# A change to a kernel

A Trainium2 kernel in Tile for eight cores. Each change is traced through the code before it is run; then its result is given, and at the end why.

## The inputs

From the reference program:

~~~python
kernel_name = 'mk_sandwich_d1_jaxref_r8_477394'
~~~

The reference program's inputs, by name, type and shape, before any split over the cores:

~~~text
L0_attn_x: bfloat16 [1, 2048, 256]
L0_attn_w_qkv: bfloat16 [256, 768]
L0_attn_w_o: bfloat16 [256, 256]
L0_ffn_ln_w: bfloat16 [256]
L0_ffn_ff_ln_w: bfloat16 [256]
L0_ffn_wq: bfloat16 [256, 2048]
L0_ffn_wk: bfloat16 [256, 512]
L0_ffn_wv: bfloat16 [256, 512]
L0_ffn_wo: bfloat16 [2048, 256]
L0_ffn_gate_w: bfloat16 [256, 8]
L0_ffn_w1: bfloat16 [8, 256, 896]
L0_ffn_w3: bfloat16 [8, 256, 896]
L0_ffn_w2: bfloat16 [8, 896, 256]
~~~

## The kernel

This version passes the check below. Parts that the changes do not touch are left out, as marked.

~~~python
import numpy as np
from contextlib import ExitStack
import concourse.bass as bass
import concourse.tile as tile
from concourse import mybir, masks
FP = mybir.dt.float32
BF = mybir.dt.bfloat16
HF = mybir.dt.float16
I32 = mybir.dt.int32
AF = mybir.ActivationFunctionType
OP = mybir.AluOpType
AX = mybir.AxisListType
GROUPS = [list(range(8))]
L1_SHIFT = -2.0
L1_MEAN, L1_HI = 2.0 ** -12, 1e9
L2_SHIFT = (-20.0, -65.0, -80.0)
L2_LO, L2_HI = 1e-30, 1e35
EPS = 1e-5
# ... lines 19 to 24 stand in the diff
    pos = (8 * np.arange(256)[None, :] + np.arange(8)[:, None]).astype(np.float32)
    inv1 = (1.0 / 10000.0 ** (np.arange(0, 16, 2, dtype=np.float32) / 16)).astype(np.float32)
    f1 = inv1[(np.arange(128) % 16) % 8]
    a1 = (pos[:, None, :] * f1[None, :, None]).astype(np.float32)
    t1 = np.stack([np.cos(a1), np.sin(a1)], axis=2)
    inv2 = (1000000.0 ** (-np.arange(0, 128, 2, dtype=np.float32) / 128)).astype(np.float32)
    f2 = inv2[np.arange(128) % 64]
    a2 = (pos[:, None, :] * f2[None, :, None]).astype(np.float32)
    sg = np.where(np.arange(128) < 64, 1.0, -1.0).astype(np.float32)[None, :, None]
    t2 = np.stack([np.cos(a2), np.sin(a2) * sg], axis=2)
    r = np.arange(128) // 16
    ik = np.arange(128) % 16
    m = np.zeros((8, 128, 4, 16), np.float32)
    for c in range(8):
        iq = np.arange(16)[None, :]
        ok = (ik[:, None] < iq) | ((ik[:, None] == iq) & (r[:, None] <= c))
        m[c] = np.where(ok, 0.0, -60000.0)[:, None, :]
    hm = (np.arange(128)[:, None] // 16 == np.arange(8)[None, :]).astype(np.float32)
    kg = (128 * np.arange(4)[:, None, None] + np.arange(8)[None, :, None] + 8 * np.arange(16)[None, None, :]).reshape(-1)
    kg = np.broadcast_to(kg, (128, 512))
# ... lines 45 to 56 stand in the diff
    hmd = nc.inline_tensor(hm, name="hm_tab")
    kgd = nc.inline_tensor(kg, name="key_tab")
    qgd = nc.inline_tensor(qg, name="query_tab")
    with ExitStack() as st:
        const = st.enter_context(tc.tile_pool(name="const", bufs=1))
        work = st.enter_context(tc.tile_pool(name="work", bufs=2))
        wpool = st.enter_context(tc.tile_pool(name="wts", bufs=NR))
        dram = st.enter_context(tc.tile_pool(name="dram", bufs=1, space=bass.MemoryType.DRAM))
        psA = st.enter_context(tc.tile_pool(name="psA", bufs=1, space=bass.MemoryType.PSUM))
        six = {}
        def banks(*pools):
            if "st" in six:
                six["st"].close()
            six["st"] = ExitStack()
            six["n"] = six.get("n", 0) + 1
            for (k, n) in pools:
                six[k] = six["st"].enter_context(tc.tile_pool(name=f"ps{k}{six['n']}", bufs=n,
# ... lines 74 to 80 stand in the diff
        def pS(shape, dt=FP, name="s"):
            return six["S"].tile(shape, dt, name=name, tag="S")
        def pG(shape, dt=FP, name="g"):
            return six["G"].tile(shape, dt, name=name, tag="G")
        def pY(shape, dt=FP, name="y"):
            return psA.tile(shape, dt, name=name, tag="y")
        K1r = [kt_([128, 8, 256], HF, f"K1r{t}") for t in range(2)]
        K2r = [kt_([128, 8, 512], HF, f"K2r{t}") for t in range(2)]
        V1h = [kt_([128, 8, 272], HF, f"V1h{t}") for t in range(2)]
        V2h = [kt_([128, 8, 512], HF, f"V2h{t}") for t in range(2)]
        oall = [dram.tile([128, 8, 256], BF, name="oall0"), kt_([128, 8, 256], BF, "oall1")]
        fgr = const.tile([128, 8, 2], HF, name="fgr")
        opened = ExitStack()
        cc = opened.enter_context(tc.collective(
            replica_groups=GROUPS, sems=13,
            shared_outs=[x[:] for x in K1r + K2r + V1h + V2h + oall + [fgr]]))
# ... lines 97 to 104 left out
        xo = kt_([128, 2, 256], BF, "xo")
        xv = ins["L0_attn_x"][0, :, :].rearrange("(t p c) d -> p t (c d)", p=128, c=8)
        nc.sync.dma_start(out=xo[:], in_=xv[:, :, bass.ds(pid * 256, 256)])
        wqkv = kt_([128, 2, 768], BF, "wqkv")
        nc.scalar.dma_start(out=wqkv[:], in_=ins["L0_attn_w_qkv"][:, :].rearrange("(k p) n -> p k n", p=128))
        rt1 = kt_([128, 2, 256], FP, "rt1")
        nc.sync.dma_start(out=rt1[:], in_=t1d[bass.ds(pid, 1), :, :].rearrange("o p (a i) -> p (o a) i", a=2))
        hmt = kt_([128, 8], FP, "hmt")
        nc.scalar.dma_start(out=hmt[:], in_=hmd[:, :])
        parity = kt_([128, 2], FP, "parity")
        nc.vector.tensor_reduce(out=parity[:], in_=hmt[:].rearrange("p (j two) -> p two j", two=2), axis=AX.X, op=OP.add)
        qx = [kt_([128, 2, 8, 128], HF, f"qx{t}") for t in range(2)]
        mask = kt_([128, 4, 16], HF, "mask")
        nc.sync.dma_start(out=mask[:], in_=mkd[bass.ds(pid, 1), :, :, :].rearrange("o p a i -> p (o a) i"))
        qgt = kt_([128, 8], FP, "qgt")
        nc.sync.dma_start(out=qgt[:], in_=qgd[bass.ds(pid, 1), :, :].rearrange("o p a -> p (o a)"))
        ident = kt_([128, 128], HF, "ident")
        masks.make_identity(nc, ident[:])
        identf = kt_([128, 128], FP, "identf")
        masks.make_identity(nc, identf[:])
        ones = kt_([128, 1], BF, "ones")
        nc.vector.memset(ones[:], 1.0)
# ... lines 127 to 136 left out
        def rsqrt_act(var_ap, nm):
# ... lines 138 to 140 left out
            nc.vector.reciprocal(r[:], t[:])
# ... lines 142 to 148 left out
        def transpose2(src, dst, pool, scale=None):
# ... lines 150 to 186 left out
        def proj1(t, col0, dst, behind=None, tag=None):
            if tag is None:
                pp = [p([128, 2, 128], FP, "pp") for p in (pS, pG)]
            else:
                pt = psA.tile([128, 2, 2, 128], FP, name="pp", tag=tag)
                pp = [pt[:, i, :, :] for i in range(2)]
# ... lines 193 to 199 left out
            ts = slice(t * 128, (t + 1) * 128)
# ... lines 201 to 206 left out
        qT1 = [kt_([128, 2, 128], HF, f"qT1{t}") for t in range(2)]
# ... lines 208 to 217 left out
        kT1, vaugs = [], []
        VPAT = "R (k i) f -> S (R i) k f"
        K1h = []
        def load_k1(t):
            K1 = kt_([128, 2, 8, 8, 16], HF, f"K1h{t}")
            K1h.append(K1)
            arrive(t, K1r[t][:])
            for m in range(2):
                c = nc.vector.tensor_copy(K1[:, m, :, :, :].rearrange("p k r i -> p r k i"),
                                          K1r[t][:, :, m * 128:(m + 1) * 128].rearrange("p r (k i) -> p r k i", i=16))
            return c
        for t in range(2):
            vaug = kt_([128, 16, 17], HF, f"vaug{t}")
            nc.vector.memset(vaug[:, :, 16:17], 1.0)
            kT = kt_([128, 256], HF, f"kT1{t}")
            kT1.append(kT)
            c = proj1(t, 256, kT[:].rearrange("p (m i) -> p m i", m=2), hold[0] if t else None, "y" if t else None)
            bcast(t, K1r[t][:], kT[:], "R p f -> S p R f")
            pv = pS([128, 256], FP, "pv")
            for k in range(2):
                nc.tensor.matmul(pv[:], lhsT=xnT[t][:, k, :], rhs=wqkv[:, k, 512:768], start=(k == 0), stop=(k == 1))
            nc.scalar.copy(vaug[:, :, 0:16], pv[:].rearrange("p (h d) -> p h d", d=16))
            vaugs.append(vaug)
            bcast(2 + t, V1h[t][:], vaug[:].rearrange("p h c -> p (h c)"), VPAT)
            if t == 0:
                proj1(t, 0, qT1[t][:], c)
                q0 = expand_q(0)
                with tc.issue_after(q0.ins):
                    hold = [load_k1(0)]
        wu = pG([128, 512], FP, "wu")
        for i in range(5):
            nc.tensor.matmul(wu[:], lhsT=xnT[1][:, 0, :], rhs=wrot[:, 0, :], start=True, stop=True)
        proj1(1, 0, qT1[1][:], c, "acc")
        expand_q(1)
        arrive(2, V1h[0][:])
        load_k1(1)
        arrive(3, V1h[1][:])
        thr = kt_([128, 2], FP, "thr")
        nc.gpsimd.tensor_scalar(thr[:], qgt[:].rearrange("p (t c) -> p t c", c=4)[:, :, 0], 1.0, L1_MEAN, OP.add, OP.mult)
        def wload(d, i):
            tc.add_manual_dep(nc.sync.dma_start(out=d, in_=i).ins, hold[0].ins.name,
                              mybir.DependencyInfo(mybir.DependencyClass.Sync, mybir.DependencyReason.DATA),
                              reason="behind an exchange of keys")
        wo1 = kt_([128, 2, 256], BF, "wo1")
        wload(wo1[:], ins["L0_attn_w_o"][:, :].rearrange("(k p) n -> p k n", p=128))
        rt2 = kt_([128, 2, 256], HF, "rt2")
        wload(rt2[:], t2d[bass.ds(pid, 1), :, :].rearrange("o p (a i) -> p (o a) i", a=2))
        lnw = kt_([128, 2], BF, "lnw")
        ffw = kt_([128, 2], BF, "ffw")
        with nc.allow_non_contiguous_dma(reason="tiny"):
            wload(lnw[:], ins["L0_ffn_ln_w"][:].rearrange("(k p) -> p k", p=128))
            wload(ffw[:], ins["L0_ffn_ff_ln_w"][:].rearrange("(k p) -> p k", p=128))
        wk2 = kt_([128, 2, 512], BF, "wk2")
        wq2 = kt_([128, 2, 2048], BF, "wq2")
        def load_qk2(dst, key, c):
            sg_ = work.tile([128, 2, 512], BF, name="wstage")
            wload(sg_[:], ins[key][:, c * 512:(c + 1) * 512].rearrange("(k p) n -> p k n", p=128))
# ... lines 275 to 279 left out
        load_qk2(wq2, "L0_ffn_wq", 0)
        wv2 = kt_([128, 2, 512], BF, "wv2")
        wload(wv2[:], ins["L0_ffn_wv"][:, :].rearrange("(k p) n -> p k n", p=128))
        gw = kt_([128, 2, 8], BF, "gw")
        wload(gw[:], ins["L0_ffn_gate_w"][:, :].rearrange("(k p) n -> p k n", p=128))
        lnf = kt_([128, 2], FP, "lnf")
        nc.vector.tensor_scalar(lnf[:], lnw[:], (1.0 + EPS) ** -0.5, None, OP.mult)
        fff = kt_([128, 2], FP, "fff")
# ... lines 288 to 299 stand in the diff
            W[e] = (ab[:, 0, :, :], ab[:, 1, :, :], c)
        Ss, Ps = {}, {}
        def steps(n, qk, ex, av, ahead=3, lag=1):
            for i in range(min(ahead, n)):
                q = qk(i)
                if i == 0:
                    yield q
            for i in range(n):
# ... lines 308 to 312 left out
                yield q
            for i in range(max(0, n - lag), n):
                av(i)
        def some(g, n):
            for _ in range(n):
                q = next(g)
            return q
        def rest(g):
            for _ in g:
                pass
# ... lines 323 to 345 left out
        def att1(t):
            O = []
            chunks = [(kt, m) for kt in range(8 * (t + 1)) for m in range(2)]
            last = 8 * (t + 1) - 1
            def qk(n):
                kt, m = chunks[n]
                q0 = q_lo(t, kt)
                S = pS([128, 8, 128], FP, "S1")
                diag = kt >= 8 * t
                for h0 in (0, 4):
                    q = nc.tensor.matmul(S[:, h0:h0 + 4, q0:128],
                                         lhsT=K1h[kt // 8][:, m, kt % 8, :, :].rearrange("p r i -> p (r i)"),
                                         rhs=qx[t][:, m, h0:h0 + 4, q0:128], start=True, stop=not diag,
                                         skip_group_check=True)
                    if diag:
                        nc.tensor.matmul(S[:, h0:h0 + 4, q0:q0 + 16], lhsT=ident[:], rhs=mask[:], start=False, stop=True,
# ... lines 362 to 370 left out
            def av(n):
                kt, m = chunks[n]
                P = Ps.pop((t, n))
                if n == 0:
                    O.append(psA.tile([128, 16, 17], FP, name="o1", tag="acc"))
# ... lines 376 to 380 left out
        kgt = kt_([128, 512], HF, "kgt")
        def safe_rows(lhsT, kchunk, scale, qg4, av, l_out):
            def scores(c):
                S = pS([128, 512], FP, "Sx")
                nc.tensor.matmul(S[:], lhsT=lhsT, rhs=kchunk(c), start=True, stop=True)
                sm = work.tile([128, 512], FP, name="sm", tag="wstage")
                nc.vector.tensor_scalar(sm[:], kgt[:], qg4[:, c:c + 1], -1e30, OP.is_gt, OP.mult)
                nc.vector.tensor_tensor(sm[:], sm[:], S[:], OP.add)
                return sm
            mx = work.tile([128, 4], FP, name="mx")
            for c in range(4):
                nc.vector.reduce_max(out=mx[:, c:c + 1], in_=scores(c)[:], axis=AX.X)
            nm = work.tile([128, 1], FP, name="nm")
            nc.vector.reduce_max(out=nm[:], in_=mx[:], axis=AX.X)
            nc.vector.tensor_scalar(nm[:], nm[:], -scale, None, OP.mult)
            l4 = work.tile([128, 4], FP, name="l4")
            for c in range(4):
                P = Pring[2 * c][:].rearrange("p h q -> p (h q)")
                nc.scalar.activation(P, scores(c)[:], AF.Exp, scale=scale, bias=nm[:], accum_out=l4[:, c:c + 1])
                pt = pS([128, 4, 128], HF, "ptx")
                for kt in range(4):
                    nc.tensor.transpose(pt[:, kt, :], P[:, kt * 128:(kt + 1) * 128], ident[:])
                PT = Pring[2 * c + 1][:]
                nc.vector.tensor_copy(PT, pt[:])
                for kt in range(4):
                    av(c * 4 + kt, PT[:, kt, :])
            nc.vector.reduce_sum(out=l_out, in_=l4[:], axis=AX.X)
# ... lines 408 to 414 left out
        xp = kt_([128, 2, 256], FP, "xp")
# ... lines 416 to 419 left out
        K2h = [None, None]
        QT = [None, None]
# ... lines 422 to 431 left out
        def rope4(dst, w, h0, hT, t, on_act, pool):
# ... lines 433 to 443 left out
            ts = slice(t * 128, (t + 1) * 128)
# ... lines 445 to 449 left out
        def chain(t, O, on_act, pool, safe=None):
            if safe is not None:
                at = safe
            else:
                l = O[:, :, 16]
                rl = work.tile([128, 16], FP, name="rl1")
                nc.vector.reciprocal(rl[:], l)
                at = work.tile([128, 256], HF, name="at")
# ... lines 458 to 482 left out
            last = rope4(kT2[:], wk2, 0, hT, t, on_act, pool)
# ... lines 484 to 500 left out
        def rope_q(t, g, on_act, pool):
            return rope4(QT[t][:, 4 * g:4 * g + 4, :], wq2, 4 * g, hTs[t], t, on_act, pool)
# ... lines 503 to 513 left out
        scale2 = 1.0 / float(np.sqrt(128.0))
        held = []
        def wo_add(t, g, OT, rl, leave=False):
            for j in range(2):
                pw = (pS if t else pG)([128, 2, 256], FP, "pw")
                for h in range(2):
                    nc.tensor.matmul(pw[:, h, :], lhsT=OT[:, 2 * j + h, :], rhs=wo2[:, 4 * g + 2 * j + h, :],
                                     start=True, stop=True)
                for h in range(2):
                    def add(j=j, h=h, pw=pw):
                        nc.vector.scalar_tensor_tensor(xp[:, t, :], pw[:, h, :], rl[:, 2 * j + h:2 * j + h + 1],
                                                       xp[:, t, :], OP.mult, OP.add)
                    if leave and j:
                        held.append((0, add))
                    else:
                        add()
        def att2(t):
# ... lines 531 to 534 left out
            def qk(n):
                g, kt = divmod(n, nk)
                q0 = q_lo(t, kt)
                S = pS([128, 4, 128], FP, "S2")
# ... lines 539 to 548 left out
            def ex(n):
# ... lines 550 to 552 left out
                S = Ss.pop(n)
                cuts = [(0, 16, 0), (16, 128, 1)] if t == 0 and kt == 0 else [(q0, 128, t + 1)]
                for (a0, a1, i) in cuts:
                    nc.scalar.activation(P[:, :, a0:a1], S[:, :, a0:a1], AF.Exp, scale=scale2, bias=L2_SHIFT[i])
                Ps[n] = P
                if t == 0:
                    a = acc.setdefault(g, [])
                    if g in (0, 3) or kt < 3:
                        a.append(P)
                    elif kt == 3:
                        p2, a[2] = a[2], work.tile([128, 4, 128], BF, name="aP")
                        nc.gpsimd.memset(a[2][:, :, 0:32], 0.0)
                        nc.gpsimd.tensor_copy(a[2][:, :, 32:48], p2[:, :, 32:48])
                        nc.gpsimd.tensor_tensor(a[2][:, :, 48:128], p2[:, :, 48:128], P[:, :, 48:128], OP.add)
                    else:
                        nc.gpsimd.tensor_tensor(a[2][:, :, q0:128], a[2][:, :, q0:128], P[:, :, q0:128], OP.add)
                    return
                if kt == 0:
                    acc[g] = [work.tile([128, 4, 128], BF, name="aL", tag="wstage"), None, P]
                a = acc[g]
                if kt == 1:
                    nc.vector.tensor_tensor(a[0][:, :, q0:128], a[2][:, :, q0:128], P[:, :, q0:128], OP.add)
                    if q0:
                        nc.vector.tensor_copy(a[0][:, :, 0:q0], a[2][:, :, 0:q0])
                elif kt in pool_kt:
                    if kt == pool_kt[0]:
                        a[2] = P
                    elif kt == pool_kt[1]:
                        a[1] = work.tile([128, 4, 128], BF, name="aP")
# ... lines 582 to 585 left out
                        nc.gpsimd.tensor_tensor(a[1][:, :, q0:128], a[2][:, :, q0:128], P[:, :, q0:128], OP.add)
                    else:
                        nc.gpsimd.tensor_tensor(a[1][:, :, q0:128], a[1][:, :, q0:128], P[:, :, q0:128], OP.add)
                elif kt > 1:
                    nc.vector.tensor_tensor(a[0][:, :, q0:128], a[0][:, :, q0:128], P[:, :, q0:128], OP.add)
            def av(n):
                g, kt = divmod(n, nk)
                q0 = q_lo(t, kt)
                if kt == 0:
                    O2[g] = psA.tile([128, 4, 128], FP, name="o2", tag=("y", "acc")[g % 2])
                P = Ps.pop(n)
                nc.tensor.matmul(O2[g][:, :, q0:128], lhsT=V2h[kt // 8][:, kt % 8, g * 128:(g + 1) * 128],
# ... lines 598 to 600 left out
                elif n == 4 * nk - 1:
                    finish(g)
            def finish(g):
                OT = work.tile([128, 4, 128], BF, name="OT")
                nc.scalar.copy(OT[:], O2[g][:])
                pl = pS([128, 4], FP, "pl")[:]
                for h in range(4):
                    parts = acc[g] if t == 0 else acc[g][:2]
                    for (i, a) in enumerate(parts):
                        nc.tensor.matmul(pl[:, h:h + 1], lhsT=a[:, h, :], rhs=ones[:], start=(i == 0),
                                         stop=(i == len(parts) - 1))
                rl = work.tile([128, 4], FP, name="rl2")
                nc.vector.reciprocal(rl[:], pl)
                ge = work.tile([128, 4], FP, name="ge")
                nc.vector.tensor_scalar(ge[:], pl, L2_LO, None, OP.is_ge)
                nc.vector.scalar_tensor_tensor(okl[:, t, 4 * g:4 * g + 4], pl, L2_HI, ge[:], OP.is_le, OP.mult)
                wo_add(t, g, OT, rl, t == 1 and g == 3)
            return steps(4 * nk, qk, ex, av)
# ... lines 619 to 624 stand in the diff
            ms = work.tile([128, 1], FP, name="ms2")
            nc.vector.scalar_tensor_tensor(ms[:], mve[:, 0:1], mve[:, 0:1], mve[:, 1:2], OP.mult, OP.add)
            r, pw = rsqrt(ms[:], "e", EPS, True)
# ... lines 628 to 633 stand in the diff
            htf = work.tile([128, 2, 128], FP, name="htf", bufs=1)
            for k in range(2):
                nc.scalar.activation(htb[:, k, t, :], p[:, k, :], AF.Copy, scale=fff[:, k:k + 1])
                nc.vector.tensor_scalar(htf[:, k, :], p[:, k, :], fff[:, k:k + 1], None, OP.mult)
            yield
            pg = pool([128, 8], FP, "pg")
            for k in range(2):
                nc.tensor.matmul(pg[:], lhsT=htf[:, k, :], rhs=gwf[:, k, :], start=(k == 0), stop=(k == 1))
            lg = work.tile([128, 8], FP, name="lg")
            nc.vector.tensor_copy(lg[:], pg[:])
            top = work.tile([128, 8], FP, name="top")
            nc.vector.max(out=top[:], in_=lg[:])
            th = work.tile([128, 1], FP, name="th")
            nc.vector.tensor_tensor(th[:], top[:, 0:1], top[:, 1:2], OP.subtract)
            nc.scalar.activation(th[:], th[:], AF.Tanh, scale=0.5)
            g2 = work.tile([128, 1], FP, name="g2")
            nc.vector.tensor_scalar(g2[:], th[:], -0.5, 0.5, OP.mult, OP.add)
            s1 = work.tile([128, 8], FP, name="s1")
            nc.vector.tensor_scalar(s1[:], lg[:], top[:, 0:1], th[:], OP.is_ge, OP.mult)
            s2 = work.tile([128, 8], FP, name="s2")
# ... lines 654 to 659 stand in the diff
        def moe_steps(items, pool, ahead, silu, nxt, left=None):
            fch = [(e, ts, f0, min(2 // len(ts), 7 - f0)) for (e, ts) in items for f0 in range(0, 7, 2 // len(ts))]
            Y = {}
            late0 = []
            if left is None:
                held[:], late0 = [], held[:]
            late = [(LATE0 + i, add) for (i, (_, add)) in enumerate(late0)]
            def gu(n):
                e, ts, f0, nf = fch[n]
                p = pool([128, 2, 256], FP, "gu")
                w = 128 * len(ts)
                for a in range(2):
                    for f in range(nf):
# ... lines 673 to 679 stand in the diff
            def act(n):
                e, ts, f0, nf = fch[n]
                p = Ss.pop(n)
                w = 128 * len(ts) * nf
                sg = work.tile([128, 256], BF, name="sg" if silu else "sgt", bufs=3 if silu else 2)
                if silu:
                    nc.scalar.activation(sg[:, 0:w], p[:, 0, 0:w], AF.Silu)
                else:
                    th = work.tile([128, 256], FP, name="tg", tag="rp", bufs=2)
                    nc.scalar.activation(th[:, 0:w], p[:, 0, 0:w], AF.Tanh, scale=0.5)
                    nc.vector.scalar_tensor_tensor(sg[:, 0:w], th[:, 0:w], 1.0, p[:, 0, 0:w], OP.add, OP.mult)
                ac = work.tile([128, 256], BF, name="ac", bufs=3)
                c = nc.vector.tensor_tensor(ac[:, 0:w], p[:, 1, 0:w], sg[:, 0:w], OP.mult)
                Ps[n] = ac
                if late and n >= late[0][0]:
                    with ExitStack() as es:
                        if late0:
                            late0.pop()
                            es.enter_context(tc.issue_after(c.ins))
                        late.pop(0)[1]()
            def down(n):
                e, ts, f0, nf = fch[n]
                ac = Ps.pop(n)
                for (i, t) in enumerate(ts):
                    if f0 == 0:
                        Y[e, t] = psA.tile([128, 256], FP, name="ye", tag=("y", "acc")[(i + turn[0]) % 2])
                    for f in range(nf):
# ... lines 707 to 713 stand in the diff
                                                           xp[:, t, :], OP.mult, OP.add)
                        late.append((n + 4, add))
                if f0 + nf == 7:
                    nxt(e)
            yield from steps(len(fch), gu, act, down, ahead=ahead)
            if left is None:
                for (_, add) in late:
                    add()
            else:
                left += late
        ob = kt_([128, 2, 256], BF, "ob")
        def final_ln(t):
            mvf = work.tile([128, 2], FP, name="mvf")
            bn(xp[:, t, :], mvf[:])
            r = rsqrt_act(mvf[:, 1:2], "f") if t else rsqrt(mvf[:, 1:2], "f")
            yf = work.tile([128, 256], FP, name="yf", tag="rp")
            nc.vector.tensor_scalar(yf[:], xp[:, t, :], mvf[:, 0:1], None, OP.subtract)
            nc.vector.scalar_tensor_tensor(ob[:, t, :], yf[:], r[:], x1[:, t, :], OP.mult, OP.add)
        ch = chain(0, O1[0], False, pY)
        next(ch)
        for c in range(1, 4):
            with tc.issue_after(hold[1].ins):
                load_qk2(wq2, "L0_ffn_wq", c)
        with tc.issue_after(some(a1, 7).ins):
            next(ch)
        with tc.issue_after(some(a1, 1).ins):
            rest(ch)
        for g in range(4):
            rope_q(0, g, False, pY)
        some(a1, 22)
# ... lines 744 to 746 left out
        next(a2)
        rest(a1)
        banks(("S", 4), ("G", 2))
        ch = chain(1, O1b[0], True, pG)
        next(ch)
        with tc.issue_after(some(a2, 14).ins):
            next(ch)
        with tc.issue_after(some(a2, 2).ins):
            rest(ch)
        load_kv2(1)
        for e in range(NR):
            load_expert(e)
        rope_q(1, 0, True, pG)
        rest(a2)
        ro = route(0, pG)
        with tc.issue_after(next(ro).ins):
            order_k2(1, range(2, 4), nc.gpsimd)
        a2 = att2(1)
        some(a2, 7)
        with tc.issue_after(hold[0].ins):
            q1 = rope_q(1, 1, True, pG)
        with tc.issue_after(some(a2, 11).ins), tc.issue_after(q1.ins):
            next(ro)
        with tc.issue_after(some(a2, 4).ins):
            rest(ro)
        some(a2, 3)
        rope_q(1, 2, True, pG)
        some(a2, 16)
        rope_q(1, 3, True, pG)
        rest(a2)
# ... lines 777 to 784 stand in the diff
        ro = route(1, pG)
        next(ro)
        with tc.issue_after(some(mo, 4 - LATE0).ins):
            next(ro)
# ... lines 789 to 818 stand in the diff
                              in_=oall[1][p0:p1])
        opened.close()
        def gather(dst, src, pattern="R p f -> S p R f"):
            with tc.collective(replica_groups=GROUPS, sems=1, shared_outs=[dst]) as c:
                n = c.remote_dma_broadcast_einops(dst, src, remote_sem=c.sems[0], repeat=pattern,
                                                   sizes={"k": 8} if "k" in pattern else None)
                c.wait_inc(c.sems[0], n, acquire=[dst])
        kall = dram.tile([128, 8, 512], HF, name="kall")
        kall1 = dram.tile([128, 8, 256], HF, name="kall1")
        def safe_kv2(t, kT2, v2):
            gather(kall[:], kT2[:].rearrange("p g i -> p (g i)"))
            gather(V2h[t][:], v2[:], VPAT)
            K2 = kt_([128, 4, 8, 8, 16], HF, f"K2h{t}")
            for g in range(4):
                for kt in range(8):
# ... lines 834 to 903 stand in the diff
~~~

## The check

Each version is built for the chip and then run in the instruction-level simulator with its race detector on. The run must end, and the outputs must be finite and agree with the reference within bounds. A version can fail by a data race, a semaphore race, a deadlock, NaN or inf, wrong values, a read of memory that it has not written, or a refusal by the build. The simulator fills memory that was never written with NaN and refuses most reads of bytes that still belong to an earlier tile. Tile gives a tile its slot at its first write; tiles of one tag take their slots in the order in which the code first writes them, while other ready work may be reordered; a deadlock over slots is found when the kernel is built. The race detector takes semaphore waits and drains, with what follows from them, as order. Queue order serves between TensorE's matmuls and transposes, except in the row-tile case below; on another engine it does not order a compute instruction's write after an earlier compute instruction's read, whatever the distance. It also counts as data races, when nothing orders them, two engines on one PSUM bank and 32-partition quadrant, reads included; two matmuls from different row tiles of one tiling mode into one bank and quadrant; and two Pool instructions in which different Q7 cores both read or both write the same 16 partitions, the cores being counted from each operand's start partition. A wait on an engine's compute instruction covers its earlier compute instructions. Most reads of SBUF or PSUM bytes last written under another tensor's name are refused, padding included.

## Change 1, to the kernel above

~~~diff
--- before.py
+++ after.py
@@ -19,6 +19,7 @@
 LATE0 = 0
 PIECES = ((9, 0, 32), (11, 32, 80), (12, 80, 128))
 NR = 4
+SP, CAP = 4, 128
 def input_shard_spec():
     return {}
 def _tables():
@@ -45,12 +46,15 @@
     qg = (8 * (np.arange(128)[None, :, None, None] + 128 * np.arange(2)[None, None, :, None])
           + np.arange(8)[:, None, None, None] - 512 * np.arange(4)[None, None, None, :]).reshape(8, 128, 8)
     c_ = np.ascontiguousarray
-    return (c_(t1.reshape(8, 128, 512).astype(np.float32)), c_(t2.reshape(8, 128, 512).astype(np.float16)),
+    tri = np.stack([np.triu(np.ones((128, 128)), 1), np.ones((128, 128)),
+                    np.broadcast_to(np.arange(128) - 1000.0, (128, 128))], axis=1)
+    return (c_(tri.astype(np.float16)), c_(t1.reshape(8, 128, 512).astype(np.float32)), c_(t2.reshape(8, 128, 512).astype(np.float16)),
             c_(m.astype(np.float16)), c_(hm), c_(kg.astype(np.float16)), c_(qg.astype(np.float32)))
 def kernel(tc, ins, outs):
     nc = tc.nc
     out = outs[0]
-    t1, t2, mk, hm, kg, qg = _tables()
+    tri_, t1, t2, mk, hm, kg, qg = _tables()
+    trid = nc.inline_tensor(tri_, name="place_tab")
     t1d = nc.inline_tensor(t1, name="rope1_tab")
     t2d = nc.inline_tensor(t2, name="rope2_tab")
     mkd = nc.inline_tensor(mk, name="mask_tab")
@@ -74,7 +78,7 @@
                                                               space=bass.MemoryType.PSUM))
         banks(("S", 4), ("G", 2))
         st.callback(lambda: six["st"].close())
-        TAG = dict(K1r0="kr", K1r1="kr1", wo2="kr", K1h0="kh0", K2h1="kh0",
+        TAG = dict(w13x="K2r1", w2x="K2r0", perm="P4", yes="P4", sps="qx1", permw="P5", permT="P6", hg="P7", K1r0="kr", K1r1="kr1", wo2="kr", K1h0="kh0", K2h1="kh0",
                    kgt="kr1", kT21="kT20", v21="v20", qx0="qx0", qx1="qx1", QT1="qx0", wqkv="QT0", wrot="wv2", rt1="wk2")
         def kt_(shape, dt, name):
             return const.tile(shape, dt, name=name, tag=TAG.get(name, name))
@@ -288,12 +292,18 @@
         nc.vector.tensor_copy(fff[:], ffw[:])
         gwf = kt_([128, 2, 8], FP, "gwf")
         nc.vector.tensor_copy(gwf[:], gw[:])
+        tri = kt_([128, 3, 128], HF, "tri")
+        wload(tri[:], trid[:, :, :])
         wo2 = kt_([128, 16, 256], BF, "wo2")
         wload(wo2[:], ins["L0_ffn_wo"][:, :].rearrange("(k p) n -> p k n", p=128))
         W = {}
-        def load_expert(e):
-            ab = wpool.tile([128, 2, 2, 896], BF, name="w13")
-            c = wpool.tile([128, 7, 256], BF, name="w2")
+        def load_expert(e, extra=False):
+            if extra:
+                ab = kt_([128, 2, 2, 896], BF, "w13x")
+                c = kt_([128, 7, 256], BF, "w2x")
+            else:
+                ab = wpool.tile([128, 2, 2, 896], BF, name="w13")
+                c = wpool.tile([128, 7, 256], BF, name="w2")
             wload(ab[:, 0, :, :], ins["L0_ffn_w1"][e, :, :].rearrange("(k p) n -> p k n", p=128))
             wload(ab[:, 1, :, :], ins["L0_ffn_w3"][e, :, :].rearrange("(k p) n -> p k n", p=128))
             wload(c[:], ins["L0_ffn_w2"][e, :, :].rearrange("(k p) n -> p k n", p=128))
@@ -619,6 +629,7 @@
         htb = kt_([128, 2, 2, 128], BF, "htb")
         we = kt_([128, 2, 8], FP, "we")
         weh = kt_([128, 2, 8], FP, "weh")
+        hnb = kt_([128, 2, 256], HF, "hnb")
         def route(t, pool):
             mve = work.tile([128, 2], FP, name="mve")
             bn(xp[:, t, :], mve[:])
@@ -628,6 +639,7 @@
             yield pw
             hn = work.tile([128, 256], FP, name="hn", bufs=1)
             nc.vector.tensor_scalar(hn[:], xp[:, t, :], r[:], None, OP.mult)
+            nc.gpsimd.tensor_copy(hnb[:, t, :], hn[:])
             p = pool([128, 2, 128], FP, "tpf")
             for k in range(2):
                 nc.tensor.transpose(p[:, k, :], hn[:, k * 128:(k + 1) * 128], identf[:])
@@ -654,6 +666,53 @@
             nc.vector.tensor_scalar(s2[:], lg[:], top[:, 1:2], g2[:], OP.is_ge, OP.mult)
             nc.vector.tensor_tensor(we[:, t, :], s1[:], s2[:], OP.add)
             nc.vector.tensor_scalar(weh[:, t, :], we[:, t, :], 0.5, None, OP.mult)
+        sparse = {}
+        def place(pool, fg):
+            n = 8 - SP
+            m = work.tile([128, 2, n], HF, name="mh")
+            nc.vector.tensor_scalar(m[:], we[:, :, SP:], 0.0, None, OP.is_gt)
+            pp = pool([128, 3, n], FP, "pos")
+            for (i, a, t, first, last) in ((0, 0, 0, True, True), (1, 1, 0, True, False), (1, 0, 1, False, True),
+                                           (2, 1, 0, True, False), (2, 1, 1, False, True)):
+                q = nc.tensor.matmul(pp[:, i, :], lhsT=tri[:, a, :], rhs=m[:, t, :], start=first, stop=last)
+            ps = work.tile([128, 2, n], FP, name="place")
+            nc.vector.scalar_tensor_tensor(ps[:], m[:], -1000.0, pp[:, 0:2, :], OP.mult, OP.add)
+            perm = kt_([128, 2, n, 128], HF, "perm")
+            pw = kt_([128, 2, n, 128], HF, "permw")
+            for t in range(2):
+                for e in range(n):
+                    nc.vector.tensor_scalar(perm[:, t, e, :], tri[:, 2, :], ps[:, t, e:e + 1], None, OP.is_equal)
+            mx = work.tile([128, 1], FP, name="mx")
+            nc.vector.tensor_reduce(out=mx[:], in_=pp[:, 2, :], axis=AX.X, op=OP.max)
+            nc.vector.tensor_scalar(fg, mx[:], CAP + 0.5, None, OP.is_le)
+            yield q
+            hg = kt_([128, 2, n, 128], BF, "hg")
+            for k in range(2):
+                ph = pool([128, n * 128], FP, "hgp")
+                for t in range(2):
+                    nc.tensor.matmul(ph[:], lhsT=hnb[:, t, k * 128:(k + 1) * 128],
+                                     rhs=perm[:, t, :, :].rearrange("p e s -> p (e s)"), start=(t == 0), stop=(t == 1))
+                nc.scalar.activation(hg[:, k, :, :].rearrange("p e s -> p (e s)"), ph[:], AF.Copy, scale=fff[:, k:k + 1])
+            for t in range(2):
+                for e in range(n):
+                    nc.gpsimd.tensor_scalar(pw[:, t, e, :], perm[:, t, e, :], we[:, t, SP + e:SP + e + 1], None, OP.mult)
+            sparse["hg"] = hg
+            sparse["y"] = kt_([128, n, 256], BF, "yes")
+            yield
+            pT = kt_([128, 2, n, 128], BF, "permT")
+            for t in range(2):
+                pt = pool([128, n, 128], HF, "pTp")
+                for e in range(n):
+                    nc.tensor.transpose(pt[:, e, :], pw[:, t, e, :], ident[:])
+                nc.scalar.copy(pT[:, t, :, :], pt[:])
+            sparse["pT"] = pT
+        def spread(t, pool):
+            a = pool([128, 256], FP, "sum")
+            for e in range(8 - SP):
+                nc.tensor.matmul(a[:], lhsT=sparse["pT"][:, t, e, :], rhs=sparse["y"][:, e, :], start=(e == 0),
+                                 stop=(e == 7 - SP))
+            nc.scalar.copy(sps[:, t, :], a[:])
+            nc.vector.tensor_tensor(xp[:, t, :], a[:], xp[:, t, :], OP.add)
         turn = [0]
         def moe(*a):
             rest(moe_steps(*a))
@@ -673,7 +732,8 @@
                         for k in range(2):
                             q = nc.tensor.matmul(p[:, a, f * w:(f + 1) * w],
                                              lhsT=W[e][a][:, k, (f0 + f) * 128:(f0 + f + 1) * 128],
-                                             rhs=htb[:, k, ts[0]:ts[-1] + 1, :].rearrange("p t q -> p (t q)"),
+                                             rhs=sparse["hg"][:, k, e - SP, :] if ts[0] == 2 else
+                                             htb[:, k, ts[0]:ts[-1] + 1, :].rearrange("p t q -> p (t q)"),
                                              start=(k == 0), stop=(k == 1))
                 Ss[n] = p
                 return q
@@ -707,7 +767,10 @@
                         c = (f * len(ts) + i) * 128
                         nc.tensor.matmul(Y[e, t][:], lhsT=ac[:, c:c + 128], rhs=W[e][2][:, f0 + f, :],
                                          start=(f0 + f == 0), stop=(f0 + f == 6))
-                    if f0 + nf == 7:
+                    if f0 + nf == 7 and t == 2:
+                        turn[0] += 1
+                        nc.scalar.copy(sparse["y"][:, e - SP, :], Y[e, t][:])
+                    elif f0 + nf == 7:
                         turn[0] += 1
                         def add(e=e, t=t):
                             nc.vector.scalar_tensor_tensor(xp[:, t, :], Y[e, t][:], (we if silu else weh)[:, t, e:e + 1],
@@ -777,8 +840,12 @@
         def load_next(e):
             if e + NR < 8:
                 load_expert(e + NR)
+        def load_on(e):
+            if e < 3:
+                load_expert(e + 5)
         def keep(e):
             pass
+        load_expert(4, True)
         moe([(0, (0,))], pG, 2, False, keep, held)
         mo = moe_steps([(e, (0,)) for e in range(1, 4)], pS, 3, True, keep)
         some(mo, 1 + LATE0 + 3)
@@ -789,30 +856,43 @@
         with tc.issue_after(some(mo, 2).ins):
             rest(ro)
         rest(mo)
+        fg = kt_([128, 2], HF, "fg")
+        sps = kt_([128, 2, 256], FP, "sps")
+        mo = moe_steps([(0, (1,)), (1, (1,)), (2, (1,)), (4, (2,)), (5, (2,)), (6, (2,)), (7, (2,)), (3, (1,))], pS, 3, True,
+                       load_on)
+        pl = place(pG, fg[:, 1:2])
+        with tc.issue_after(some(mo, 2).ins):
+            next(pl)
+        with tc.issue_after(some(mo, 5).ins):
+            next(pl)
         okm = work.tile([128, 1], FP, name="okm")
         nc.vector.tensor_reduce(out=okm[:], in_=okl[:].rearrange("p t h -> p (t h)"), axis=AX.X, op=OP.min)
-        fg = kt_([128, 2], HF, "fg")
-        nc.vector.tensor_copy(fg[:], okm[:].to_broadcast([128, 2]))
+        nc.vector.tensor_copy(fg[:, 0:1], okm[:])
         bcast(10, fgr[:], fg[:], "R p f -> S p R f")
-        moe([(e, (1,)) for e in range(4)], pS, 3, True, load_next)
-        moe([(e, (0, 1)) for e in range(4, 5)] + [(e, (0,)) for e in range(5, 8)], pS, 3, True, keep)
+        some(mo, 9)
+        rest(pl)
+        some(mo, 15)
+        spread(0, pG)
         final_ln(0)
         bcast(8, oall[0][:], ob[:, 0, :], "R p f -> S p R f")
+        spread(1, pG)
         def store(t, eng):
             eng.dma_start(out=out[0, t * 1024:(t + 1) * 1024, :].rearrange("(p c) d -> p c d", c=8), in_=oall[t][:])
         arrive(8, oall[0][:])
         store(0, nc.sync)
-        moe([(e, (1,)) for e in range(5, 8)], pS, 3, True, keep)
+        rest(mo)
         final_ln(1)
         for (i, p0, p1) in PIECES:
             bcast(i, oall[1][p0:p1], ob[p0:p1, 1, :], "R p f -> S p R f")
         arrive(10, fgr[:])
-        okb = work.tile([128, 1], BF, name="okb")
-        nc.vector.tensor_reduce(out=okb[:], in_=fgr[:].rearrange("p r f -> p (r f)"), axis=AX.X, op=OP.min)
-        pk = pG([1, 1], FP, "pk")
-        nc.tensor.matmul(pk[:], lhsT=okb[:], rhs=ones[:], start=True, stop=True)
+        okb = work.tile([128, 2], BF, name="okb")
+        nc.vector.tensor_reduce(out=okb[:], in_=fgr[:].rearrange("p r f -> p f r"), axis=AX.X, op=OP.min)
+        pk = pG([1, 2], FP, "pk")
+        nc.tensor.matmul(pk[:], lhsT=ones[:], rhs=okb[:], start=True, stop=True)
+        ok2 = kt_([1, 2], FP, "ok2")
+        nc.vector.tensor_scalar(ok2[:], pk[:], 127.5, None, OP.is_ge)
         ok = kt_([1, 1], I32, "ok")
-        nc.vector.tensor_scalar(ok[:], pk[:], 127.5, None, OP.is_ge)
+        nc.vector.scalar_tensor_tensor(ok[:], ok2[:, 0:1], 2.0, ok2[:, 1:2], OP.mult, OP.add)
         for (i, p0, p1) in PIECES:
             arrive(i, oall[1][p0:p1])
             nc.sync.dma_start(out=out[0, 1024 + 8 * p0:1024 + 8 * p1, :].rearrange("(p c) d -> p c d", c=8),
@@ -834,70 +914,81 @@
                     c0 = g * 128 + kt * 16
                     nc.sync.dma_start(out=K2[:, g, kt, :, :], in_=kall[:, :, c0:c0 + 16])
             K2h[t] = K2
-        okv = nc.values_load(ok[0:1, 0:1], min_val=0, max_val=1)
-        with tc.If(okv < 1):
-            nc.sync.dma_start(out=kgt[:], in_=kgd[:, :])
-            K1h = []
-            for t in range(2):
-                gather(kall1[:], kT1[t][:])
-                gather(V1h[t][:], vaugs[t][:].rearrange("p h c -> p (h c)"), VPAT)
-                K1 = kt_([128, 2, 8, 8, 16], HF, f"K1h{t}")
-                for m in range(2):
-                    for kt in range(8):
-                        c0 = m * 128 + kt * 16
-                        nc.sync.dma_start(out=K1[:, m, kt, :, :], in_=kall1[:, :, c0:c0 + 16])
-                K1h.append(K1)
-            ats = []
-            for t in range(2):
-                q = const.tile([128, 2, 8, 128], HF, name="qxs", tag="qx0")
-                for m in range(2):
-                    for h in range(8):
-                        nc.vector.tensor_scalar(q[:, m, h, :], qT1[t][:, m, :], hmt[:, h:h + 1], None, OP.mult)
-                at = work.tile([128, 256], HF, name="at")
-                with tc.For_i(0, 2) as m, tc.For_i(0, 8) as h8:
-                    v1x = work.tile([128, 16, 16], HF, name="v1x", bufs=1)
-                    k1x = const.tile([128, 2048], HF, name="k1x", tag="QT0")
-                    for hf in range(2):
-                        nc.vector.tensor_copy(v1x[:, hf * 8:(hf + 1) * 8, :],
-                                              V1h[hf][:, :, bass.ds(h8 * 17 + m * 136, 16)])
-                        nc.vector.tensor_copy(k1x[:, hf * 1024:(hf + 1) * 1024],
-                                              K1h[hf][:].rearrange("p m k r i -> p (m k r i)")[:, bass.ds(m * 1024, 1024)])
-                    ob_ = psA.tile([128, 16], FP, name="osx", tag="y")
-                    q1 = work.tile([128, 128], HF, name="q1x", bufs=1)
-                    nc.vector.tensor_copy(q1[:], q[:].rearrange("p m h q -> p (m h q)")[:, bass.ds(m * 1024 + h8 * 128, 128)])
-                    def avx(kt, PT, ob_=ob_):
-                        nc.tensor.matmul(ob_[:], lhsT=PT, rhs=v1x[:, kt, :], start=(kt == 0), stop=(kt == 15))
-                    lx = work.tile([128, 1], FP, name="lx")
-                    safe_rows(q1[:], lambda c: k1x[:, c * 512:(c + 1) * 512], 0.25, qgt[:, 4 * t:4 * t + 4], avx, lx[:])
-                    nc.vector.reciprocal(lx[:], lx[:])
-                    nc.vector.tensor_scalar(at[:, bass.ds(m * 128 + h8 * 16, 16)], ob_[:], lx[:], None, OP.mult)
-                ats.append(at)
-            for t in range(2):
-                rest(chain(t, None, False, pG, ats[t]))
-                for g in range(4):
-                    rope_q(t, g, False, pG)
-            for t in range(2):
-                for g in range(4):
-                    lx = work.tile([128, 4], FP, name="lx2")
-                    OT = work.tile([128, 4, 128], BF, name="OT")
-                    for j in range(4):
-                        ob_ = psA.tile([128, 128], FP, name="osx", tag="y")
-                        def avx(kt, PT, ob_=ob_, g=g):
-                            nc.tensor.matmul(ob_[:], lhsT=V2h[kt // 8][:, kt % 8, g * 128:(g + 1) * 128], rhs=PT,
-                                             start=(kt == 0), stop=(kt == 15))
-                        def kch(c, g=g):
-                            return K2h[c // 2][:, g, :, :, :].rearrange("p k r i -> p (k r i)")[
-                                :, (c % 2) * 512:(c % 2 + 1) * 512]
-                        safe_rows(QT[t][:, 4 * g + j, :], kch, scale2, qgt[:, 4 * t:4 * t + 4], avx, lx[:, j:j + 1])
-                        nc.vector.tensor_copy(OT[:, j, :], ob_[:])
-                    rl = work.tile([128, 4], FP, name="rl2")
-                    nc.vector.reciprocal(rl[:], lx[:])
-                    wo_add(t, g, OT, rl)
-                rest(route(t, pS))
-            for e in range(NR):
-                load_expert(e)
-            moe([(e, (0, 1)) for e in range(8)], pS, 3, True, load_next)
-            for t in range(2):
-                final_ln(t)
-                gather(oall[t][:], ob[:, t, :])
-                store(t, nc.sync)
+        okv = nc.values_load(ok[0:1, 0:1], min_val=0, max_val=3)
+        with tc.If(okv < 3):
+            with tc.If(okv > 1):
+                for t in range(2):
+                    nc.vector.tensor_tensor(xp[:, t, :], xp[:, t, :], sps[:, t, :], OP.subtract)
+                for e in range(SP, 8):
+                    load_expert(e)
+                moe([(e, (0, 1)) for e in range(SP, 8)], pS, 3, True, keep)
+                for t in range(2):
+                    final_ln(t)
+                    gather(oall[t][:], ob[:, t, :])
+                    store(t, nc.sync)
+            with tc.If(okv < 2):
+                nc.sync.dma_start(out=kgt[:], in_=kgd[:, :])
+                K1h = []
+                for t in range(2):
+                    gather(kall1[:], kT1[t][:])
+                    gather(V1h[t][:], vaugs[t][:].rearrange("p h c -> p (h c)"), VPAT)
+                    K1 = kt_([128, 2, 8, 8, 16], HF, f"K1h{t}")
+                    for m in range(2):
+                        for kt in range(8):
+                            c0 = m * 128 + kt * 16
+                            nc.sync.dma_start(out=K1[:, m, kt, :, :], in_=kall1[:, :, c0:c0 + 16])
+                    K1h.append(K1)
+                ats = []
+                for t in range(2):
+                    q = const.tile([128, 2, 8, 128], HF, name="qxs", tag="qx0")
+                    for m in range(2):
+                        for h in range(8):
+                            nc.vector.tensor_scalar(q[:, m, h, :], qT1[t][:, m, :], hmt[:, h:h + 1], None, OP.mult)
+                    at = work.tile([128, 256], HF, name="at")
+                    with tc.For_i(0, 2) as m, tc.For_i(0, 8) as h8:
+                        v1x = work.tile([128, 16, 16], HF, name="v1x", bufs=1)
+                        k1x = const.tile([128, 2048], HF, name="k1x", tag="QT0")
+                        for hf in range(2):
+                            nc.vector.tensor_copy(v1x[:, hf * 8:(hf + 1) * 8, :],
+                                                  V1h[hf][:, :, bass.ds(h8 * 17 + m * 136, 16)])
+                            nc.vector.tensor_copy(k1x[:, hf * 1024:(hf + 1) * 1024],
+                                                  K1h[hf][:].rearrange("p m k r i -> p (m k r i)")[:, bass.ds(m * 1024, 1024)])
+                        ob_ = psA.tile([128, 16], FP, name="osx", tag="y")
+                        q1 = work.tile([128, 128], HF, name="q1x", bufs=1)
+                        nc.vector.tensor_copy(q1[:], q[:].rearrange("p m h q -> p (m h q)")[:, bass.ds(m * 1024 + h8 * 128, 128)])
+                        def avx(kt, PT, ob_=ob_):
+                            nc.tensor.matmul(ob_[:], lhsT=PT, rhs=v1x[:, kt, :], start=(kt == 0), stop=(kt == 15))
+                        lx = work.tile([128, 1], FP, name="lx")
+                        safe_rows(q1[:], lambda c: k1x[:, c * 512:(c + 1) * 512], 0.25, qgt[:, 4 * t:4 * t + 4], avx, lx[:])
+                        nc.vector.reciprocal(lx[:], lx[:])
+                        nc.vector.tensor_scalar(at[:, bass.ds(m * 128 + h8 * 16, 16)], ob_[:], lx[:], None, OP.mult)
+                    ats.append(at)
+                for t in range(2):
+                    rest(chain(t, None, False, pG, ats[t]))
+                    for g in range(4):
+                        rope_q(t, g, False, pG)
+                for t in range(2):
+                    for g in range(4):
+                        lx = work.tile([128, 4], FP, name="lx2")
+                        OT = work.tile([128, 4, 128], BF, name="OT")
+                        for j in range(4):
+                            ob_ = psA.tile([128, 128], FP, name="osx", tag="y")
+                            def avx(kt, PT, ob_=ob_, g=g):
+                                nc.tensor.matmul(ob_[:], lhsT=V2h[kt // 8][:, kt % 8, g * 128:(g + 1) * 128], rhs=PT,
+                                                 start=(kt == 0), stop=(kt == 15))
+                            def kch(c, g=g):
+                                return K2h[c // 2][:, g, :, :, :].rearrange("p k r i -> p (k r i)")[
+                                    :, (c % 2) * 512:(c % 2 + 1) * 512]
+                            safe_rows(QT[t][:, 4 * g + j, :], kch, scale2, qgt[:, 4 * t:4 * t + 4], avx, lx[:, j:j + 1])
+                            nc.vector.tensor_copy(OT[:, j, :], ob_[:])
+                        rl = work.tile([128, 4], FP, name="rl2")
+                        nc.vector.reciprocal(rl[:], lx[:])
+                        wo_add(t, g, OT, rl)
+                    rest(route(t, pS))
+                for e in range(NR):
+                    load_expert(e)
+                moe([(e, (0, 1)) for e in range(8)], pS, 3, True, load_next)
+                for t in range(2):
+                    final_ln(t)
+                    gather(oall[t][:], ob[:, t, :])
+                    store(t, nc.sync)
~~~

### Trace

1. The hunks, in order.
- Constants: `SP, CAP = 4, 128`.
- `_tables` returns a `tri` table (128, 3, 128) as fp16, and `trid` is its inline tensor.
- `TAG`: `w13x` goes to `K2r1`, `w2x` to `K2r0`, `perm` and `yes` to `P4`, `sps` to `qx1`, `permw` to `P5`, `permT` to `P6`, `hg` to `P7`.
- `tri` is loaded, and `load_expert` gains an `extra` form in the const pool.
- `hnb` [128, 2, 256] HF is written by Pool in `route`.
- New `place` and `spread` use PSUM tag G.
- `gu` reads `hg` for `ts[0] == 2`, and `down` copies to `yes`.
- The MoE schedule is rebuilt with 8 items; `fg` has two columns; `ok` takes 0..3.
- The fallback is split into two nested `If` blocks.

2. `tri` arithmetic. `np.triu(ones, 1)` as lhsT gives output row j the sum over k < j, which is the exclusive prefix. For t=1, ones times `m[:, 0]` plus triu times `m[:, 1]` continues the count. A selected token holds pos - 1000, compared with `arange - 1000`, whose values -1000..-873 are exact in fp16. An unselected token holds pos >= 0, which matches no negative entry. A position of 128 or more gives at least -872 and matches nothing. The one-hot is right.

3. Could the groups in `pp` clear one another? Five matmuls write slices 0, 1 and 2 of one bank. Group 0 starts and stops alone; group 1 starts and is finished by the next matmul; group 2 likewise. The Trainium skill's PSUM page says `first_mm` clears bits over the bank and leaves the data. No group is open while another starts, so earlier sums stay.

4. Is `hg` made before `gu` reads it? The 8 items give 4 chunks each (f0 = 0, 2, 4, 6), 32 in all. In `steps` with ahead=3, `some(mo, 2)` has issued qk 0..3, and five more give 0..8. The second `next(pl)` then sets `sparse["hg"]` and `sparse["y"]`. Expert 4's first chunk is 12, in the following `some(mo, 9)`, which ends at qk 17. The names exist before their reads.

5. Is `yes` complete before `spread(0)`? After `some(mo, 9)` the loop is at i = 14; 15 more bring i = 29, with lag 1 giving down(28). Expert 7 occupies chunks 24..27, so its `nc.scalar.copy(sparse["y"][:, e - SP, :], ...)` is issued. `rest(pl)` has made `permT` by then. Only expert 3 for t=1 remains, which touches `xp[:, 1, :]`, added later by `rest(mo)`. The values for t=0 are complete.

6. Do the weights fit their slots? `load_on` loads 5, 6 and 7 after experts 0, 1 and 2 of t=1, into the four `wts` buffers, while expert 3 keeps its own until the end. Expert 4 sits in `K2r1`: 2·2·896·2 = 7168 bytes against 8·512·2 = 8192. `w2x` is 3584 bytes in `K2r0`. `safe_kv2` reads through `kall` and makes new `K2h` tiles, with no printed read of `K2r` after the load. The readers in `order_k2` are left out.

7. `perm` and `yes` share `P4`. `perm` is read by the `hgp` matmuls and by `nc.gpsimd.tensor_scalar(pw...)`, all written before the first `yes` copy. `yes` waits on reads that do not depend on it, so that handover is free of a cycle.

8. `sps` takes `qx1`: 2048 bytes against 4096. The fallback builds `qxs` on tag `qx0` and has no printed read of `qx[1]`. `sps` is written by both `spread` calls before the `okv > 1` branch subtracts it. That handover closes too.

9. The flag: the `[128, 1]` ones against `okb` [128, 2] give [1, 2] sums of 128 when all pass. `ok = 2*att + cap`, so 3 skips, 2 redoes experts 4..7 and 0 or 1 redoes everything. Both columns of `fg` are written before `bcast(10, ...)`. PSUM readers here are VectorE or ScalarE only; Pool's `pw` and `hnb` operands are in SBUF.

10. Who else holds `P4`..`P7`? `safe_rows` uses `P = Pring[2 * c][:]...` and `PT = Pring[2 * c + 1][:]` for c = 0..3, thus Pring[0]..Pring[7]. The definition of `Pring` is in lines left out. Yet `kt_` uses a tile's own name as its tag when `TAG` has no entry, so mapping five new tiles to `P4`..`P7` reuses the slots of earlier tiles only if tiles named P4..P7 exist. Eight ring entries indexed 0..7 fit those names. The printed shapes agree: each holds [128, 4, 128].

11. Are those tiles made anew before the fallback writes them? The fallback, printed whole, makes new `K1h`, `qxs`, `k1x` and, in `safe_kv2`, `K2h`. `Pring` is not rebuilt there, nor inside `safe_rows`. So with c=2, `nc.scalar.activation(P, ...)` writes the old Pring[4], and `tensor_copy(PT, pt[:])` the old Pring[5]; c=3 writes the old 6 and 7.

12. Follow the slots. The const pool has `bufs=1`. Pring[4] took slot P4 at its first write, during attention. Its release depends on all its accessors, among them those inside `If(okv < 2)`. `perm` needs slot P4 for its first write in `place`. The `If` stands after `okv`, which depends on `ok`, on `fgr`, on `fg`; and `hg`, `yes` and thus `xp` hang on `perm` as well. So `perm` waits for a release that waits for a block that waits for `perm`. The wait is there whether or not the branch is ever taken, since scheduling happens at build.

13. `permw` on `P5`, `permT` on `P6` and `hg` on `P7` meet the same cycle. By contrast `kgt` on `kr1` and `wo2` on `kr` follow tiles with no printed later accessor.

14. Weighing. Routing, placement, expert order and flag encoding hold. The forecast is a slot deadlock at build over `P4`..`P7`, certain if `Pring` holds the tiles of those tags, as the tag names indicate. The doubt is the unprinted definition of `Pring`. A space refusal cannot be totalled from the printed lines.

Verdict before the run: it deadlocks (chance of passing: 24 in 100).

### Result

The version passed the check.

## Why change 1 passed

A near version deadlocked:

~~~text
concourse.bass_interp.DeadlockException: Deadlock detected!
Tile w13_7415 (needed by I-3483, BassTileConditionalBlock from kernel.py::927) is waiting for a slot of tag 'w13' (without tag= or offset=, a tile's tag is its name) of pool 'wts' (bufs=4); only 3 of that tag's slots are held (by w13_2636, w13_2720, w13_2782), but this control-flow block can't start until as many are free as its body uses.
If the tiles on a line above must be live at the same time, raise bufs= for their tag or give some of them another tag.
Core 0 deadlocked waiting for tile slot w13_7415 (space=SB, bytes=917504, tag=Some("w13_wts_101")) in instruction I-3483
~~~

From that version to this one:

~~~diff
--- before.py
+++ after.py
@@ -920,4 +920,6 @@
                 for t in range(2):
                     nc.vector.tensor_tensor(xp[:, t, :], xp[:, t, :], sps[:, t, :], OP.subtract)
+                for e in range(SP, 8):
+                    load_expert(e)
                 moe([(e, (0, 1)) for e in range(SP, 8)], pS, 3, True, keep)
                 for t in range(2):
~~~

The fragile place is the `wts` pool (4 buffers of tag `w13`) across the two inner arms. Both arms stand inside `with tc.If(okv < 3)`. The arm `okv < 2` runs `load_expert(e)` for four experts before its `moe`, whose `load_next` loads the other four, so its body uses all 4 `w13` slots. The message states the rule: a control-flow block cannot start until as many slots are free as its body uses.

The near version lacked `for e in range(SP, 8): load_expert(e)`. Its `okv > 1` arm then read experts 5, 6 and 7 from the tiles that `load_on` had written outside the conditional; expert 4 sat in the const tile `w13x`. That makes exactly three `w13` tiles, likely w13_2636, w13_2720 and w13_2782. They were still held when the next block asked for four: counted from the hunk at line 920, line 927 of the near version is `with tc.If(okv < 2)`. The likely reason is that outer tiles read inside an arm are released only after the whole outer `If`, which contains the waiting block.

With the reload, the first arm reads only expert weights that it loads itself. The outer three have their last access in the main path and free their slots before the conditional. The new loads end with their arm.

On a chip. No chip run of this version is shown, and a pass in the simulator leaves that open.

The trace in hindsight. Steps 12 and 13 went wrong, and with them the forecast of step 14: they let the old `Pring` tiles' accesses in the arm hold `P4` to `P7`. Step 11's "`Pring` is not rebuilt there" agrees with the printed lines. Step 10 had tied `Pring` to those tags by a likeness of names; no printed line gives the tags of `Pring`. Nor do the shapes support the tie, as its "printed shapes agree" suggests: with n = 4, `perm`, `permw`, `permT`, `hg` and `yes` each hold 1024 values per partition, twice the 512 of a ring entry as `safe_rows` uses it. The pass refutes the cycle, and the near run had already got past `place` to a conditional block waiting for a `w13` slot. Which unprinted arrangement avoids it, no run shows.

Step 6 counted the four `wts` buffers for the main path and stopped. No step visited `load_expert(e)` in either arm. The printed `for e in range(SP, 8)` reload, `for e in range(NR)` and `moe` calls would have shown the real slot question and its answer: the `okv > 1` arm touches no outer `w13` tile. Steps 2 to 5 and 9 recount correctly.

To carry over. When a conditional arm is added beside another that fills a pool tag's slots, list which tiles of that tag each arm reads from outside and check that all the slots its body uses can be free when it starts. Do not infer that two tiles share a slot from a likeness of names.
